# A change to a kernel

A Trainium2 kernel in Tile for eight cores. Each change is traced through the code before it is run; then its result is given, and at the end why.

## The inputs

From the reference program:

~~~python
kernel_name = 'mk_xattn_ffn_d1_seqx_r2_380688'
~~~

The reference program's inputs, by name, type and shape, before any split over the cores:

~~~text
x: bfloat16 [8, 512, 1024]
ctx_512: bfloat16 [8, 512, 256]
L0_ffn_select_weight: bfloat16 [8, 1024, 8]
L0_ffn_select_mean_diff: bfloat16 [8, 1024]
L0_ffn_imp_center: bfloat16 [8]
L0_ffn_imp_slope: bfloat16 [8]
L0_ffn_lora_update: bfloat16 [8, 1024, 8]
L0_ffn_lora_degen: bfloat16 [8, 1024, 8]
L0_ffn_bias_w: bfloat16 [8, 1024]
L0_ffn_debias_w: bfloat16 [8, 1024]
~~~

## The kernel

This version passes the check below.

~~~python
import concourse.bass as bass
from concourse import mybir
BF = mybir.dt.bfloat16
F32 = mybir.dt.float32
ALU = mybir.AluOpType
ACTF = mybir.ActivationFunctionType
AX = mybir.AxisListType
QC = 4
TC = 4
E = 1024
EPS = 1e-5
SCALE = 1.0 / (32.0 ** 0.5)
def input_shard_spec():
    s = (("core_a", "core_b", "hbm"), None, None)
    return {"x": s, "ctx_512": s}
def kernel(tc, ins, outs):
    nc = tc.nc
    x, ctx = ins["x"], ins["ctx_512"]
    out = outs[0]
    from contextlib import ExitStack
    st = ExitStack()
    const = st.enter_context(tc.sbuf_pool(name="const", bufs=1))
    work = st.enter_context(tc.sbuf_pool(name="work", bufs=2))
    ptp = st.enter_context(tc.sbuf_pool(name="ptp", bufs=4))
    ps_s = st.enter_context(tc.psum_pool(name="ps_s", bufs=3))
    ps_o = st.enter_context(tc.psum_pool(name="ps_o", bufs=1))
    ps_m = st.enter_context(tc.psum_pool(name="ps_m", bufs=1))
    x_sb = const.tile([128, QC, E], BF, name="x_sb")
    c_sb = const.tile([128, TC, 256], BF, name="c_sb")
    nc.sync.dma_start(out=x_sb[:, 0, :], in_=x[0, 0:128, :])
    nc.scalar.dma_start(out=c_sb[:], in_=ctx[0].rearrange("(p c) e -> p c e", p=128))
    for qc in range(1, QC):
        nc.sync.dma_start(out=x_sb[:, qc, :], in_=x[0, qc * 128:(qc + 1) * 128, :])
    w_raw = const.tile([128, 8, 64], BF, name="w_raw")
    u_raw = const.tile([128, 8, 64], BF, name="u_raw")
    g_raw = const.tile([128, 8, 64], BF, name="g_raw")
    m_raw = const.tile([128, 8, 8], BF, name="m_raw")
    db_raw = const.tile([128, 8, 8], BF, name="db_raw")
    dgT = const.tile([72, E], BF, name="dgT")
    nc.sync.dma_start(out=w_raw[:], in_=ins["L0_ffn_select_weight"].ap().rearrange("n (p k) s -> p n (k s)", k=8))
    nc.sync.dma_start(out=u_raw[:], in_=ins["L0_ffn_lora_update"].ap().rearrange("n (p k) s -> p n (k s)", k=8))
    nc.sync.dma_start(out=g_raw[:], in_=ins["L0_ffn_lora_degen"].ap().rearrange("n (p k) s -> p n (k s)", k=8))
    nc.sync.dma_start(out=m_raw[:], in_=ins["L0_ffn_select_mean_diff"].ap().rearrange("n (p k) -> p n k", k=8))
    nc.sync.dma_start(out=db_raw[:], in_=ins["L0_ffn_debias_w"].ap().rearrange("n (p k) -> p n k", k=8))
    nc.sync.dma_start(out=dgT[64:72, :], in_=ins["L0_ffn_bias_w"][:, :])
    cen_b = const.tile([128, 8], BF, name="cen_b")
    slp_b = const.tile([128, 8], BF, name="slp_b")
    nc.sync.dma_start(out=cen_b[:], in_=ins["L0_ffn_imp_center"].ap().rearrange("(o n) -> o n", o=1).broadcast_to([128, 8]))
    nc.sync.dma_start(out=slp_b[:], in_=ins["L0_ffn_imp_slope"].ap().rearrange("(o n) -> o n", o=1).broadcast_to([128, 8]))
    ident = const.tile([128, 128], BF, name="ident")
    nc.gpsimd.memset(ident[:], 1.0)
    nc.gpsimd.affine_select(out=ident[:], in_=ident[:], compare_op=ALU.is_equal, fill=0.0, base=0,
                            pattern=[[-1, 128]], channel_multiplier=1)
    mhalf = const.tile([128, 4], F32, name="mhalf")
    nc.gpsimd.memset(mhalf[:], -0.5)
    prio = const.tile([128, 8], F32, name="prio")
    nc.gpsimd.iota(prio[:], pattern=[[-1, 8]], base=8, channel_multiplier=0, allow_small_or_imprecise_dtypes=True)
    v_sb = const.tile([128, TC, 8, 33], BF, name="v_sb")
    nc.gpsimd.memset(v_sb[:], 1.0)
    nc.gpsimd.tensor_copy(v_sb[:, :, :, 0:32], c_sb[:].rearrange("p c (k d) -> p c k d", d=32))
    kT = const.tile([128, 2, TC, 128], BF, name="kT")
    for half in range(2):
        pk = ps_m.tile([128, TC, 128], BF, tag="m", name="pk")
        for t in range(TC):
            nc.tensor.transpose(pk[:, t, :], c_sb[:, t, half * 128:(half + 1) * 128], ident[:])
        nc.scalar.copy(kT[:, half], pk[:])
    def layernorm(src, nchunk, dst, perm=False):
        mv = work.tile([128, 4, 2], F32, tag="mv", name="mv")
        for i in range(nchunk):
            stt = work.tile([128, 2, 6], F32, tag="bst", name="bst")
            for hf in range(2):
                nc.vector.bn_stats(out=stt[:, hf, :], in_=src[i][:, hf * 512:(hf + 1) * 512])
            nc.vector.bn_aggr(out=mv[:, i, :], in_=stt[:])
        ve = work.tile([128, 4], F32, tag="ve", name="ve")
        nc.vector.tensor_scalar_add(ve[:, 0:nchunk], mv[:, 0:nchunk, 1], EPS)
        rs = work.tile([128, 4], F32, tag="rs", name="rs")
        nc.gpsimd.tensor_tensor(out=rs[:, 0:nchunk], in0=ve[:, 0:nchunk], in1=mhalf[:, 0:nchunk], op=ALU.pow)
        for i in range(nchunk):
            v = (lambda a: a.rearrange("p (h v g d) -> p h g v d", v=4, g=4, d=32)) if perm else (lambda a: a)
            d = dst[i].rearrange("p (h g v d) -> p h g v d", v=4, g=4, d=32) if perm else dst[i]
            nc.vector.tensor_scalar(out=d, in0=v(src[i]), scalar1=mv[:, i, 0:1], scalar2=rs[:, i:i + 1],
                                    op0=ALU.subtract, op1=ALU.mult)
        return mv, rs
    qT = const.tile([128, QC, 8, 128], BF, name="qT")
    def prep_q(chunks):
        qs = [work.tile([128, E], BF, tag="q", name="q") for _ in chunks]
        layernorm([x_sb[:, c, :] for c in chunks], len(chunks), [q[:] for q in qs], perm=True)
        for q, c in zip(qs, chunks):
            pq = ps_m.tile([128, 8, 128], BF, tag="m", name="pq")
            for j in range(8):
                nc.tensor.transpose(pq[:, j, :], q[:, j * 128:(j + 1) * 128], ident[:])
            nc.vector.tensor_copy(qT[:, c], pq[:])
    wall = const.tile([128, 8, 8, 17], BF, name="wall")
    cst = const.tile([128, 8, 17], F32, name="cst")
    def prep_ffn():
        nc.gpsimd.tensor_copy(wall[:, :, :, 0:8], w_raw[:].rearrange("p n (k s) -> p k n s", s=8))
        nc.gpsimd.tensor_copy(wall[:, :, :, 8], m_raw[:].rearrange("p n k -> p k n"))
        nc.gpsimd.tensor_copy(wall[:, :, :, 9:17], u_raw[:].rearrange("p n (k s) -> p k n s", s=8))
        pc = ps_m.tile([128, 8, 17], F32, tag="m", name="pc")
        for n in range(8):
            for k in range(8):
                nc.tensor.matmul(pc[:, n, 0:9], lhsT=m_raw[:, n, k:k + 1].broadcast_to([128, 128]),
                                 rhs=wall[:, k, n, 0:9], start=(k == 0), stop=(k == 7))
        for n in range(8):
            for k in range(8):
                nc.tensor.matmul(pc[:, n, 9:17], lhsT=db_raw[:, n, k:k + 1].broadcast_to([128, 128]),
                                 rhs=wall[:, k, n, 9:17], start=(k == 0), stop=(k == 7))
        nc.vector.tensor_copy(cst[:], pc[:])
        pd = ps_m.tile([64, 8, 128], BF, tag="m", name="pd")
        gal = const.tile([128, 8, 64], BF, name="gal")
        nc.gpsimd.tensor_copy(gal[:].rearrange("p k (n h) -> p k n h", h=8), g_raw[:].rearrange("p n (k h) -> p k n h", h=8))
        for k in range(8):
            nc.tensor.transpose(pd[:, k, :], gal[:, k, :], ident[:])
        nc.vector.tensor_copy(dgT[0:64, :].rearrange("p (q k) -> p k q", k=8), pd[:])
    x2 = [const.tile([128, E], F32, name=f"x2_{i}") for i in range(QC)]
    def attention(qc):
        pending = []
        o_t = [None]
        def pv(pt, heads, slot0, po):
            for hs, (half, kvl, g) in enumerate(heads):
                kv = half * 4 + kvl
                for t in range(TC):
                    nc.tensor.matmul(po[:, slot0 + hs, :], lhsT=pt[:, hs, t * 128:(t + 1) * 128],
                                     rhs=v_sb[:, t, kv, :], start=(t == 0), stop=(t == TC - 1))
        for half in range(2):
            for gp in range(2):
                po = ps_o.tile([128, 8, 33], F32, tag="o", name="po")
                for gi in range(2):
                    g = gp * 2 + gi
                    for pr in range(2):
                        heads = [(half, pr * 2 + i, g) for i in range(2)]
                        sc = ps_s.tile([128, 2, 512], F32, tag="s", name="sc")
                        for t in range(TC):
                            for hs, (h_, kvl, g_) in enumerate(heads):
                                b = kvl * 32
                                nc.tensor.matmul(sc[:, hs, t * 128:(t + 1) * 128],
                                                 lhsT=kT[b:b + 32, half, t, :],
                                                 rhs=qT[b:b + 32, qc, half * 4 + g, :],
                                                 start=True, stop=True, tile_position=(b, 0))
                        pt = ptp.tile([128, 2, 512], BF, tag="pt", name="pt")
                        nc.scalar.activation(out=pt[:], in_=sc[:], func=ACTF.Exp, scale=SCALE)
                        pv(pt, heads, gi * 4 + pr * 2, po)
                rc = work.tile([128, 8], F32, tag="rc", name="rc")
                nc.vector.reciprocal(rc[:], po[:, :, 32])
                on = work.tile([128, 8, 32], F32, tag="on", name="on")
                nc.vector.tensor_tensor(out=on[:], in0=po[:, :, 0:32],
                                        in1=rc[:].unsqueeze(2).broadcast_to([128, 8, 32]), op=ALU.mult)
                def fv(ap):
                    return ap.rearrange("p (h k g d) -> p h g k d", h=2, k=4, g=4)[:, half, gp * 2:gp * 2 + 2]
                nc.gpsimd.tensor_tensor(out=fv(x2[qc][:]), in0=fv(x_sb[:, qc, :]),
                                        in1=on[:].rearrange("p (g k) d -> p g k d", g=2), op=ALU.add)
    gather = const.tile([128, 8, QC, E], BF, name="gather")
    def ffn(qc):
        h = work.tile([128, E], BF, tag="h", name="h")
        mv, rs = layernorm([x2[qc][:]], 1, [h[:]])
        ph = ps_m.tile([128, 8, 128], BF, tag="m", name="ph")
        hv = h[:].rearrange("p (q k) -> p q k", k=8)
        for k in range(8):
            nc.tensor.transpose(ph[:, k, :], hv[:, :, k], ident[:])
        hT = work.tile([128, 8, 128], BF, tag="hT", name="hT")
        nc.vector.tensor_copy(hT[:], ph[:])
        pr = ps_m.tile([128, 8, 17], F32, tag="m", name="pr")
        for k in range(8):
            nc.tensor.matmul(pr[:].rearrange("p n s -> p (n s)"), lhsT=hT[:, k, :],
                             rhs=wall[:, k].rearrange("p n s -> p (n s)"), start=(k == 0), stop=(k == 7))
        hh = work.tile([128, 1], F32, tag="hh", name="hh")
        nc.vector.scalar_tensor_tensor(out=hh[:], in0=rs[:, 0:1], scalar=rs[:, 0:1], in1=mv[:, 0, 1:2],
                                       op0=ALU.mult, op1=ALU.mult)
        nc.vector.tensor_scalar_mul(hh[:], hh[:], float(E))
        df = work.tile([128, 8, 8], F32, tag="df", name="df")
        nc.vector.tensor_tensor(out=df[:], in0=pr[:, :, 0:8], in1=cst[:, :, 0:8], op=ALU.subtract)
        den = work.tile([128, 8], F32, tag="den", name="den")
        nc.vector.scalar_tensor_tensor(out=den[:], in0=pr[:, :, 8], scalar=-2.0, in1=cst[:, :, 8],
                                       op0=ALU.mult, op1=ALU.add)
        za = work.tile([128, 8, 8], F32, tag="za", name="za")
        nc.vector.tensor_tensor(out=za[:], in0=pr[:, :, 9:17], in1=cst[:, :, 9:17], op=ALU.subtract)
        nc.vector.tensor_scalar_add(den[:], den[:], hh[:, 0:1])
        nc.vector.tensor_tensor(out=df[:], in0=df[:], in1=df[:], op=ALU.mult)
        num = work.tile([128, 8], F32, tag="num", name="num")
        nc.vector.tensor_reduce(out=num[:], in_=df[:], axis=AX.X, op=ALU.add)
        nc.vector.reciprocal(den[:], den[:])
        nc.vector.tensor_tensor(out=num[:], in0=num[:], in1=den[:], op=ALU.mult)
        nc.vector.tensor_tensor(out=num[:], in0=num[:], in1=cen_b[:], op=ALU.subtract)
        nc.vector.tensor_tensor(out=num[:], in0=num[:], in1=slp_b[:], op=ALU.mult)
        ez = work.tile([128, 8], F32, tag="ez", name="ez")
        nc.scalar.activation(out=ez[:], in_=num[:], func=ACTF.Exp, scale=-1.0)
        gt = work.tile([128, 8], F32, tag="gt", name="gt")
        nc.vector.tensor_scalar_add(gt[:], ez[:], 1.0)
        nc.vector.reciprocal(gt[:], gt[:])
        gm = work.tile([128, 1], F32, tag="gm", name="gm")
        nc.vector.tensor_reduce(out=gm[:], in_=gt[:], axis=AX.X, op=ALU.max)
        oh = work.tile([128, 8], F32, tag="oh", name="oh")
        nc.vector.scalar_tensor_tensor(out=oh[:], in0=gt[:], scalar=gm[:, 0:1], in1=prio[:],
                                       op0=ALU.is_equal, op1=ALU.mult)
        cm = work.tile([128, 1], F32, tag="cm", name="cm")
        nc.vector.tensor_reduce(out=cm[:], in_=oh[:], axis=AX.X, op=ALU.max)
        nc.vector.tensor_scalar(out=oh[:], in0=oh[:], scalar1=cm[:, 0:1], scalar2=gm[:, 0:1],
                                op0=ALU.is_equal, op1=ALU.mult)
        z = work.tile([128, 72], BF, tag="z", name="z")
        nc.vector.tensor_tensor(out=z[:, 0:64].rearrange("p (n s) -> p n s", s=8), in0=za[:],
                                in1=oh[:].unsqueeze(2).broadcast_to([128, 8, 8]), op=ALU.mult)
        nc.vector.tensor_copy(z[:, 64:72], oh[:])
        pz = ps_m.tile([72, 128], BF, tag="m", name="pz")
        nc.tensor.transpose(pz[:], z[:], ident[:])
        zT = work.tile([72, 128], BF, tag="zT", name="zT")
        nc.vector.tensor_copy(zT[:], pz[:])
        om = work.tile([128, 1], F32, tag="om", name="om")
        nc.vector.tensor_scalar(out=om[:], in0=gm[:], scalar1=-1.0, scalar2=1.0, op0=ALU.mult, op1=ALU.add)
        nc.vector.scalar_tensor_tensor(out=x2[qc][:], in0=h[:], scalar=om[:, 0:1], in1=x2[qc][:],
                                       op0=ALU.mult, op1=ALU.add)
        y = work.tile([128, E], BF, tag="y", name="y")
        for hf in range(2):
            sl = slice(hf * 512, (hf + 1) * 512)
            pf = ps_m.tile([128, 512], F32, tag="m", name="pf")
            nc.tensor.matmul(pf[:], lhsT=zT[:], rhs=dgT[:, sl], start=True, stop=True)
            nc.vector.tensor_tensor(out=y[:, sl], in0=pf[:], in1=x2[qc][:, sl], op=ALU.add)
        with tc.collective(replica_groups=[list(range(8))], shared_outs=[gather[:, :, qc, :]], sems=1) as cc:
            (recv,) = cc.sems
            inc = cc.remote_dma_broadcast_einops(gather[:, :, qc, :], y[:], remote_sem=recv, repeat="R p f -> S p R f")
            cc.wait_inc(recv, inc, acquire=[gather[:, :, qc, :]])
        nc.sync.dma_start(out=out[:, qc * 128:(qc + 1) * 128, :].rearrange("r p f -> p r f"), in_=gather[:, :, qc, :])
    prep_q([0])
    prep_q([1, 2, 3][:2])
    prep_q([3])
    prep_ffn()
    for qc in range(QC):
        attention(qc)
        ffn(qc)
    st.close()
~~~

## The check

Each version is built for the chip and then run in the instruction-level simulator with its race detector on. The run must end, and the outputs must be finite and agree with the reference within bounds. A version can fail by a data race, a semaphore race, a deadlock, NaN or inf, wrong values, a read of memory that it has not written, or a refusal by the build. The simulator fills memory that was never written with NaN and refuses most reads of bytes that still belong to an earlier tile. Tile gives a tile its slot at its first write; tiles of one tag take their slots in the order in which the code first writes them, while other ready work may be reordered; a deadlock over slots is found when the kernel is built.

## Change 1, to the kernel above

~~~diff
--- before.py
+++ after.py
@@ -1,23 +1,29 @@
+from contextlib import ExitStack
 import concourse.bass as bass
 from concourse import mybir
+from concourse.kernels.custom_comms.operand import get_peer_info
+from concourse.libnrt import ArmIdentity
 BF = mybir.dt.bfloat16
 F32 = mybir.dt.float32
 ALU = mybir.AluOpType
 ACTF = mybir.ActivationFunctionType
 AX = mybir.AxisListType
-QC = 4
-TC = 4
+ET = mybir.EngineType
 E = 1024
 EPS = 1e-5
 SCALE = 1.0 / (32.0 ** 0.5)
+CHUNKS = [(0, 1), (128, 1), (256, 1), (384, 2), (448, 4), (480, 4)]
 def input_shard_spec():
     s = (("core_a", "core_b", "hbm"), None, None)
     return {"x": s, "ctx_512": s}
+def chip(arm):
+    base = int(arm) - int(arm) % 8
+    by_rank = {a.logical % 8: a.pa for a in (ArmIdentity(base + j, n=512) for j in range(8))}
+    return [by_rank[r] for r in range(8)]
 def kernel(tc, ins, outs):
     nc = tc.nc
     x, ctx = ins["x"], ins["ctx_512"]
     out = outs[0]
-    from contextlib import ExitStack
     st = ExitStack()
     const = st.enter_context(tc.sbuf_pool(name="const", bufs=1))
     work = st.enter_context(tc.sbuf_pool(name="work", bufs=2))
@@ -25,148 +31,252 @@
     ps_s = st.enter_context(tc.psum_pool(name="ps_s", bufs=3))
     ps_o = st.enter_context(tc.psum_pool(name="ps_o", bufs=1))
     ps_m = st.enter_context(tc.psum_pool(name="ps_m", bufs=1))
-    x_sb = const.tile([128, QC, E], BF, name="x_sb")
-    c_sb = const.tile([128, TC, 256], BF, name="c_sb")
-    nc.sync.dma_start(out=x_sb[:, 0, :], in_=x[0, 0:128, :])
-    nc.scalar.dma_start(out=c_sb[:], in_=ctx[0].rearrange("(p c) e -> p c e", p=128))
-    for qc in range(1, QC):
-        nc.sync.dma_start(out=x_sb[:, qc, :], in_=x[0, qc * 128:(qc + 1) * 128, :])
-    w_raw = const.tile([128, 8, 64], BF, name="w_raw")
-    u_raw = const.tile([128, 8, 64], BF, name="u_raw")
-    g_raw = const.tile([128, 8, 64], BF, name="g_raw")
-    m_raw = const.tile([128, 8, 8], BF, name="m_raw")
-    db_raw = const.tile([128, 8, 8], BF, name="db_raw")
+    x_sb = [const.tile([128, E], BF, name=f"x_sb{i}") for i in range(4)]
+    c_sb = const.tile([128, 4, 256], BF, name="c_sb")
+    nc.sync.dma_start(out=x_sb[0][:, 0:512], in_=x[0, 0:128, 0:512])
+    nc.scalar.dma_start(out=x_sb[0][:, 512:1024], in_=x[0, 0:128, 512:1024])
+    nc.sync.dma_start(out=c_sb[:], in_=ctx[0].rearrange("(p c) e -> p c e", p=128))
+    for qc in range(1, 4):
+        nc.sync.dma_start(out=x_sb[qc][:], in_=x[0, qc * 128:(qc + 1) * 128, :])
+    w_raw = const.tile([128, 8, 4, 16], BF, name="w_raw")
+    u_raw = const.tile([128, 8, 4, 16], BF, name="u_raw")
+    g_raw = const.tile([128, 8, 4, 16], BF, name="g_raw")
+    mdb = const.tile([16, E], BF, name="mdb")
     dgT = const.tile([72, E], BF, name="dgT")
-    nc.sync.dma_start(out=w_raw[:], in_=ins["L0_ffn_select_weight"].ap().rearrange("n (p k) s -> p n (k s)", k=8))
-    nc.sync.dma_start(out=u_raw[:], in_=ins["L0_ffn_lora_update"].ap().rearrange("n (p k) s -> p n (k s)", k=8))
-    nc.sync.dma_start(out=g_raw[:], in_=ins["L0_ffn_lora_degen"].ap().rearrange("n (p k) s -> p n (k s)", k=8))
-    nc.sync.dma_start(out=m_raw[:], in_=ins["L0_ffn_select_mean_diff"].ap().rearrange("n (p k) -> p n k", k=8))
-    nc.sync.dma_start(out=db_raw[:], in_=ins["L0_ffn_debias_w"].ap().rearrange("n (p k) -> p n k", k=8))
+    nc.sync.dma_start(out=mdb[0:8, :], in_=ins["L0_ffn_select_mean_diff"][:, :])
+    nc.sync.dma_start(out=mdb[8:16, :], in_=ins["L0_ffn_debias_w"][:, :])
+    for t_, nm in ((w_raw, "L0_ffn_select_weight"), (u_raw, "L0_ffn_lora_update"), (g_raw, "L0_ffn_lora_degen")):
+        for n in range(8):
+            nc.sync.dma_start(out=t_[:, n], in_=ins[nm].ap()[n].rearrange("(j p b) s -> p j (b s)", j=4, b=2))
     nc.sync.dma_start(out=dgT[64:72, :], in_=ins["L0_ffn_bias_w"][:, :])
     cen_b = const.tile([128, 8], BF, name="cen_b")
     slp_b = const.tile([128, 8], BF, name="slp_b")
     nc.sync.dma_start(out=cen_b[:], in_=ins["L0_ffn_imp_center"].ap().rearrange("(o n) -> o n", o=1).broadcast_to([128, 8]))
     nc.sync.dma_start(out=slp_b[:], in_=ins["L0_ffn_imp_slope"].ap().rearrange("(o n) -> o n", o=1).broadcast_to([128, 8]))
+    xres = []
+    for ci, (t0, s) in enumerate(CHUNKS):
+        if s == 1:
+            xres.append(x_sb[ci])
+            continue
+        n, fs = 128 // s, E // s
+        xr = const.tile([128, fs], BF, name=f"xr{ci}")
+        for i in range(s):
+            nc.sync.dma_start(out=xr[i * n:(i + 1) * n, :], in_=x[0, t0:t0 + n, i * fs:(i + 1) * fs])
+        xres.append(xr)
     ident = const.tile([128, 128], BF, name="ident")
     nc.gpsimd.memset(ident[:], 1.0)
     nc.gpsimd.affine_select(out=ident[:], in_=ident[:], compare_op=ALU.is_equal, fill=0.0, base=0,
                             pattern=[[-1, 128]], channel_multiplier=1)
-    mhalf = const.tile([128, 4], F32, name="mhalf")
+    mhalf = const.tile([128, 1], F32, name="mhalf")
     nc.gpsimd.memset(mhalf[:], -0.5)
+    kTz = const.tile([128, 2, 4, 4, 128], BF, name="kTz")
+    nc.gpsimd.memset(kTz[:, 0], 0.0)
+    v_sb = const.tile([128, 4, 8, 33], BF, name="v_sb")
+    nc.gpsimd.memset(v_sb[:], 1.0)
+    nc.gpsimd.memset(kTz[:, 1], 0.0)
+    nc.gpsimd.tensor_copy(v_sb[:, :, :, 0:32], c_sb[:].rearrange("p c (k d) -> p c k d", d=32))
+    qT = [const.tile([128, 8, 128], BF, name=f"qT{i}") for i in range(4)]
+    def rstd(ve):
+        rs = work.tile([128, 1], F32, tag="rs", name="rs")
+        nc.gpsimd.tensor_tensor(out=rs[:], in0=ve[:], in1=mhalf[:], op=ALU.pow)
+        return rs
+    def prep_q(c):
+        stt = work.tile([128, 2, 6], F32, tag="bst", name="bst")
+        for hf in range(2):
+            nc.vector.bn_stats(out=stt[:, hf, :], in_=x_sb[c][:, hf * 512:(hf + 1) * 512])
+        mv = work.tile([128, 2], F32, tag="mv", name="mv")
+        nc.vector.bn_aggr(out=mv[:], in_=stt[:])
+        ve = work.tile([128, 1], F32, tag="ve", name="ve")
+        nc.vector.tensor_scalar_add(ve[:], mv[:, 1:2], EPS)
+        rs = rstd(ve)
+        yield
+        for half in range(2):
+            q = work.tile([128, 4, 4, 32], BF, tag="q", name="q")
+            nc.vector.tensor_scalar(
+                out=q[:].rearrange("p g v d -> p v g d"),
+                in0=x_sb[c][:, half * 512:(half + 1) * 512].rearrange("p (v g d) -> p v g d", v=4, g=4),
+                scalar1=mv[:, 0:1], scalar2=rs[:, 0:1], op0=ALU.subtract, op1=ALU.mult)
+            pq = ps_m.tile([128, 4, 128], BF, tag="m", name="pq")
+            for g in range(4):
+                nc.tensor.transpose(pq[:, g, :], q[:, g].rearrange("p v d -> p (v d)"), ident[:])
+            nc.vector.tensor_copy(qT[c][:, half * 4:half * 4 + 4, :], pq[:])
+            yield
+    def prep_k(half, copy):
+        pk = ps_m.tile([128, 4, 128], BF, tag="m", name="pk")
+        for t in range(4):
+            nc.tensor.transpose(pk[:, t, :], c_sb[:, t, half * 128:(half + 1) * 128], ident[:])
+        for kvl in range(4):
+            copy(kTz[kvl * 32:kvl * 32 + 32, half, kvl], pk[kvl * 32:kvl * 32 + 32])
+    wall = const.tile([128, 8, 8, 17], BF, name="wall")
+    cst = const.tile([128, 8, 17], F32, name="cst")
+    blk = {}
+    def prep_ffn():
+        for n in range(8):
+            nc.gpsimd.tensor_copy(wall[:, :, n, 0:8].rearrange("p (j b) s -> p j b s", b=2),
+                                  w_raw[:, n].rearrange("p j (b s) -> p j b s", b=2))
+        yield
+        pm = ps_m.tile([128, 8, 16], BF, tag="m", name="pm")
+        mv_ = mdb[:].rearrange("n (j p b) -> n j b p", j=4, b=2)
+        for kb in range(8):
+            nc.tensor.transpose(pm[:, kb, :], mv_[:, kb // 2, kb % 2, :], ident[0:16, 0:16])
+        mdT = const.tile([128, 8, 16], BF, name="mdT")
+        nc.vector.tensor_copy(mdT[:], pm[:])
+        nc.gpsimd.tensor_copy(wall[:, :, :, 8], mdT[:, :, 0:8])
+        yield
+        for n in range(8):
+            nc.gpsimd.tensor_copy(wall[:, :, n, 9:17].rearrange("p (j b) s -> p j b s", b=2),
+                                  u_raw[:, n].rearrange("p j (b s) -> p j b s", b=2))
+        msk = const.tile([16, 8, 17], F32, name="msk")
+        nc.gpsimd.memset(msk[:], 1.0)
+        nc.gpsimd.affine_select(out=msk[:, :, 0:9], in_=msk[:, :, 0:9], compare_op=ALU.is_equal, fill=0.0, base=0,
+                                pattern=[[-1, 8], [0, 9]], channel_multiplier=1)
+        nc.gpsimd.affine_select(out=msk[:, :, 9:17], in_=msk[:, :, 9:17], compare_op=ALU.is_equal, fill=0.0, base=-8,
+                                pattern=[[-1, 8], [0, 8]], channel_multiplier=1)
+        ones16 = const.tile([16, 128], F32, name="ones16")
+        nc.gpsimd.memset(ones16[:], 1.0)
+        yield
+        pc = ps_m.tile([16, 8, 17], F32, tag="m", name="pc")
+        for kb in range(8):
+            nc.tensor.matmul(pc[:].rearrange("p n s -> p (n s)"), lhsT=mdT[:, kb, :],
+                             rhs=wall[:, kb].rearrange("p n s -> p (n s)"), start=(kb == 0), stop=(kb == 7))
+        cm = const.tile([16, 8, 17], F32, name="cm")
+        nc.vector.tensor_tensor(out=cm[:], in0=pc[:], in1=msk[:], op=ALU.mult)
+        yield
+        pb = ps_m.tile([128, 8, 17], F32, tag="m", name="pb")
+        nc.tensor.matmul(pb[:].rearrange("p n s -> p (n s)"), lhsT=ones16[:], rhs=cm[:].rearrange("p n s -> p (n s)"),
+                         start=True, stop=True)
+        nc.vector.tensor_copy(cst[:], pb[:])
+        yield
+        gal = const.tile([128, 8, 64], BF, name="gal")
+        for n in range(8):
+            nc.gpsimd.tensor_copy(gal[:, :, n * 8:n * 8 + 8].rearrange("p (j b) h -> p j b h", b=2),
+                                  g_raw[:, n].rearrange("p j (b h) -> p j b h", b=2))
+        pd = ps_m.tile([64, 8, 128], BF, tag="m", name="pd")
+        for kb in range(8):
+            nc.tensor.transpose(pd[:, kb, :], gal[:, kb, :], ident[:])
+        nc.vector.tensor_copy(dgT[0:64, :].rearrange("h (j p b) -> h j b p", j=4, b=2),
+                              pd[:].rearrange("h (j b) p -> h j b p", b=2))
+        for s in (2, 4):
+            n = 128 // s
+            b = const.tile([128, 128], F32, name=f"blk{s}")
+            nc.gpsimd.memset(b[:], 0.0)
+            for dl in range(-(s - 1), s):
+                nc.gpsimd.affine_select(out=b[:], in_=b[:], compare_op=ALU.not_equal, fill=1.0 / s, base=dl * n,
+                                        pattern=[[-1, 128]], channel_multiplier=1)
+            blk[s] = b
+        yield
     prio = const.tile([128, 8], F32, name="prio")
     nc.gpsimd.iota(prio[:], pattern=[[-1, 8]], base=8, channel_multiplier=0, allow_small_or_imprecise_dtypes=True)
-    v_sb = const.tile([128, TC, 8, 33], BF, name="v_sb")
-    nc.gpsimd.memset(v_sb[:], 1.0)
-    nc.gpsimd.tensor_copy(v_sb[:, :, :, 0:32], c_sb[:].rearrange("p c (k d) -> p c k d", d=32))
-    kT = const.tile([128, 2, TC, 128], BF, name="kT")
-    for half in range(2):
-        pk = ps_m.tile([128, TC, 128], BF, tag="m", name="pk")
-        for t in range(TC):
-            nc.tensor.transpose(pk[:, t, :], c_sb[:, t, half * 128:(half + 1) * 128], ident[:])
-        nc.scalar.copy(kT[:, half], pk[:])
-    def layernorm(src, nchunk, dst, perm=False):
-        mv = work.tile([128, 4, 2], F32, tag="mv", name="mv")
-        for i in range(nchunk):
-            stt = work.tile([128, 2, 6], F32, tag="bst", name="bst")
-            for hf in range(2):
-                nc.vector.bn_stats(out=stt[:, hf, :], in_=src[i][:, hf * 512:(hf + 1) * 512])
-            nc.vector.bn_aggr(out=mv[:, i, :], in_=stt[:])
-        ve = work.tile([128, 4], F32, tag="ve", name="ve")
-        nc.vector.tensor_scalar_add(ve[:, 0:nchunk], mv[:, 0:nchunk, 1], EPS)
-        rs = work.tile([128, 4], F32, tag="rs", name="rs")
-        nc.gpsimd.tensor_tensor(out=rs[:, 0:nchunk], in0=ve[:, 0:nchunk], in1=mhalf[:, 0:nchunk], op=ALU.pow)
-        for i in range(nchunk):
-            v = (lambda a: a.rearrange("p (h v g d) -> p h g v d", v=4, g=4, d=32)) if perm else (lambda a: a)
-            d = dst[i].rearrange("p (h g v d) -> p h g v d", v=4, g=4, d=32) if perm else dst[i]
-            nc.vector.tensor_scalar(out=d, in0=v(src[i]), scalar1=mv[:, i, 0:1], scalar2=rs[:, i:i + 1],
-                                    op0=ALU.subtract, op1=ALU.mult)
-        return mv, rs
-    qT = const.tile([128, QC, 8, 128], BF, name="qT")
-    def prep_q(chunks):
-        qs = [work.tile([128, E], BF, tag="q", name="q") for _ in chunks]
-        layernorm([x_sb[:, c, :] for c in chunks], len(chunks), [q[:] for q in qs], perm=True)
-        for q, c in zip(qs, chunks):
-            pq = ps_m.tile([128, 8, 128], BF, tag="m", name="pq")
-            for j in range(8):
-                nc.tensor.transpose(pq[:, j, :], q[:, j * 128:(j + 1) * 128], ident[:])
-            nc.vector.tensor_copy(qT[:, c], pq[:])
-    wall = const.tile([128, 8, 8, 17], BF, name="wall")
-    cst = const.tile([128, 8, 17], F32, name="cst")
-    def prep_ffn():
-        nc.gpsimd.tensor_copy(wall[:, :, :, 0:8], w_raw[:].rearrange("p n (k s) -> p k n s", s=8))
-        nc.gpsimd.tensor_copy(wall[:, :, :, 8], m_raw[:].rearrange("p n k -> p k n"))
-        nc.gpsimd.tensor_copy(wall[:, :, :, 9:17], u_raw[:].rearrange("p n (k s) -> p k n s", s=8))
-        pc = ps_m.tile([128, 8, 17], F32, tag="m", name="pc")
-        for n in range(8):
-            for k in range(8):
-                nc.tensor.matmul(pc[:, n, 0:9], lhsT=m_raw[:, n, k:k + 1].broadcast_to([128, 128]),
-                                 rhs=wall[:, k, n, 0:9], start=(k == 0), stop=(k == 7))
-        for n in range(8):
-            for k in range(8):
-                nc.tensor.matmul(pc[:, n, 9:17], lhsT=db_raw[:, n, k:k + 1].broadcast_to([128, 128]),
-                                 rhs=wall[:, k, n, 9:17], start=(k == 0), stop=(k == 7))
-        nc.vector.tensor_copy(cst[:], pc[:])
-        pd = ps_m.tile([64, 8, 128], BF, tag="m", name="pd")
-        gal = const.tile([128, 8, 64], BF, name="gal")
-        nc.gpsimd.tensor_copy(gal[:].rearrange("p k (n h) -> p k n h", h=8), g_raw[:].rearrange("p n (k h) -> p k n h", h=8))
-        for k in range(8):
-            nc.tensor.transpose(pd[:, k, :], gal[:, k, :], ident[:])
-        nc.vector.tensor_copy(dgT[0:64, :].rearrange("p (q k) -> p k q", k=8), pd[:])
-    x2 = [const.tile([128, E], F32, name=f"x2_{i}") for i in range(QC)]
-    def attention(qc):
-        pending = []
-        o_t = [None]
-        def pv(pt, heads, slot0, po):
-            for hs, (half, kvl, g) in enumerate(heads):
-                kv = half * 4 + kvl
-                for t in range(TC):
-                    nc.tensor.matmul(po[:, slot0 + hs, :], lhsT=pt[:, hs, t * 128:(t + 1) * 128],
-                                     rhs=v_sb[:, t, kv, :], start=(t == 0), stop=(t == TC - 1))
-        for half in range(2):
-            for gp in range(2):
-                po = ps_o.tile([128, 8, 33], F32, tag="o", name="po")
-                for gi in range(2):
-                    g = gp * 2 + gi
-                    for pr in range(2):
-                        heads = [(half, pr * 2 + i, g) for i in range(2)]
-                        sc = ps_s.tile([128, 2, 512], F32, tag="s", name="sc")
-                        for t in range(TC):
-                            for hs, (h_, kvl, g_) in enumerate(heads):
-                                b = kvl * 32
-                                nc.tensor.matmul(sc[:, hs, t * 128:(t + 1) * 128],
-                                                 lhsT=kT[b:b + 32, half, t, :],
-                                                 rhs=qT[b:b + 32, qc, half * 4 + g, :],
-                                                 start=True, stop=True, tile_position=(b, 0))
-                        pt = ptp.tile([128, 2, 512], BF, tag="pt", name="pt")
-                        nc.scalar.activation(out=pt[:], in_=sc[:], func=ACTF.Exp, scale=SCALE)
-                        pv(pt, heads, gi * 4 + pr * 2, po)
-                rc = work.tile([128, 8], F32, tag="rc", name="rc")
-                nc.vector.reciprocal(rc[:], po[:, :, 32])
-                on = work.tile([128, 8, 32], F32, tag="on", name="on")
-                nc.vector.tensor_tensor(out=on[:], in0=po[:, :, 0:32],
-                                        in1=rc[:].unsqueeze(2).broadcast_to([128, 8, 32]), op=ALU.mult)
-                def fv(ap):
-                    return ap.rearrange("p (h k g d) -> p h g k d", h=2, k=4, g=4)[:, half, gp * 2:gp * 2 + 2]
-                nc.gpsimd.tensor_tensor(out=fv(x2[qc][:]), in0=fv(x_sb[:, qc, :]),
-                                        in1=on[:].rearrange("p (g k) d -> p g k d", g=2), op=ALU.add)
-    gather = const.tile([128, 8, QC, E], BF, name="gather")
-    def ffn(qc):
-        h = work.tile([128, E], BF, tag="h", name="h")
-        mv, rs = layernorm([x2[qc][:]], 1, [h[:]])
-        ph = ps_m.tile([128, 8, 128], BF, tag="m", name="ph")
-        hv = h[:].rearrange("p (q k) -> p q k", k=8)
-        for k in range(8):
-            nc.tensor.transpose(ph[:, k, :], hv[:, :, k], ident[:])
-        hT = work.tile([128, 8, 128], BF, tag="hT", name="hT")
+    NCH = len(CHUNKS)
+    x2 = [const.tile([128, E // s], F32, name=f"x2_{ci}") for ci, (t0, s) in enumerate(CHUNKS)]
+    gat = [const.tile([128, 8, E // s], BF, name=f"gat{ci}") for ci, (t0, s) in enumerate(CHUNKS)]
+    bst2 = [const.tile([128, 4 // s, 6], F32, name=f"bst2_{ci}") for ci, (t0, s) in enumerate(CHUNKS)]
+    class Round:
+        def __init__(self, ci, off, left):
+            self.ci, self.off, self.left, self.po = ci, off, left, None
+    def units():
+        for ci, (t0, s) in enumerate(CHUNKS):
+            if s == 1:
+                for half in range(2):
+                    for kp in range(2):
+                        r = Round(ci, half * 512 + kp * 256, 4)
+                        for kvl in (2 * kp, 2 * kp + 1):
+                            for gp in range(2):
+                                yield ci, r, half, [kvl], gp * 2, 2
+            elif s == 2:
+                for kp in range(2):
+                    r = Round(ci, kp * 256, 4)
+                    for half in range(2):
+                        for kvl in (2 * kp, 2 * kp + 1):
+                            yield ci, r, half, [kvl], 0, 4
+            else:
+                r = Round(ci, 0, 4)
+                for half in range(2):
+                    for kp in range(2):
+                        yield ci, r, half, [2 * kp, 2 * kp + 1], 0, 4
+    def qk_exp(u):
+        ci, r, half, kvls, g0, ng = u
+        t0, s = CHUNKS[ci]
+        n = 128 // s
+        qc, off = t0 // 128, t0 % 128
+        sc = ps_s.tile([128, len(kvls), 4, ng, n], F32, tag="s", name="sc")
+        for ki, kvl in enumerate(kvls):
+            for t in range(4):
+                nc.tensor.matmul(sc[:, ki, t], lhsT=kTz[:, half, kvl, t, :],
+                                 rhs=qT[qc][:, half * 4 + g0:half * 4 + g0 + ng, off:off + n], start=True, stop=True)
+        pt = ptp.tile([128, len(kvls), 4, ng, n], BF, tag="pt", name="pt")
+        nc.scalar.activation(out=pt[:].rearrange("p a b c d -> p (a b c d)"),
+                             in_=sc[:].rearrange("p a b c d -> p (a b c d)"), func=ACTF.Exp, scale=SCALE)
+        return pt
+    def pv(u, pt):
+        ci, r, half, kvls, g0, ng = u
+        t0, s = CHUNKS[ci]
+        n = 128 // s
+        if r.po is None:
+            r.po = ps_o.tile([128, 8, 33], F32, tag="o", name="po")
+        for ki, kvl in enumerate(kvls):
+            part = {1: 0, 2: half, 4: half * 2 + kvl // 2}[s]
+            for gi in range(ng):
+                slot = (kvl % 2) * 4 + g0 + gi
+                for t in range(4):
+                    nc.tensor.matmul(r.po[part * n:part * n + n, slot, :], lhsT=pt[:, ki, t, gi, :],
+                                     rhs=v_sb[:, t, half * 4 + kvl, :], start=(t == 0), stop=(t == 3),
+                                     tile_position=(0, part * n))
+        r.left -= 1
+        if r.left == 0:
+            rc = work.tile([128, 8], F32, tag="rc", name="rc")
+            nc.vector.reciprocal(rc[:], r.po[:, :, 32])
+            on = work.tile([128, 8, 32], F32, tag="on", name="on")
+            nc.vector.tensor_tensor(out=on[:], in0=r.po[:, :, 0:32],
+                                    in1=rc[:].unsqueeze(2).broadcast_to([128, 8, 32]), op=ALU.mult)
+            eng = nc.vector if s == 4 else nc.gpsimd
+            eng.tensor_tensor(out=x2[ci][:, r.off:r.off + 256], in0=xres[ci][:, r.off:r.off + 256],
+                              in1=on[:].rearrange("p k d -> p (k d)"), op=ALU.add)
+            nc.vector.bn_stats(out=bst2[ci][:, r.off // 256, :], in_=x2[ci][:, r.off:r.off + 256])
+    def ffn(ci, cc):
+        t0, s = CHUNKS[ci]
+        n, fs, nb = 128 // s, E // s, 8 // s
+        mv = work.tile([128, 2], F32, tag="mv2", name="mv2")
+        nc.vector.bn_aggr(out=mv[:], in_=bst2[ci][:])
+        ve = work.tile([128, 1], F32, tag="ve2", name="ve2")
+        if s == 1:
+            mean = mv[:, 0:1]
+            nc.vector.tensor_scalar_add(ve[:], mv[:, 1:2], EPS)
+        else:
+            nc.vector.scalar_tensor_tensor(out=mv[:, 1:2], in0=mv[:, 0:1], scalar=mv[:, 0:1], in1=mv[:, 1:2],
+                                           op0=ALU.mult, op1=ALU.add)
+            pmv = ps_m.tile([128, 2], F32, tag="m", name="pmv")
+            nc.tensor.matmul(pmv[:], lhsT=blk[s][:], rhs=mv[:], start=True, stop=True)
+            mvc = work.tile([128, 2], F32, tag="mvc", name="mvc")
+            nc.vector.tensor_copy(mvc[:], pmv[:])
+            mean = mvc[:, 0:1]
+            nc.vector.scalar_tensor_tensor(out=ve[:], in0=mvc[:, 0:1], scalar=mvc[:, 0:1], in1=mvc[:, 1:2],
+                                           op0=ALU.mult, op1=ALU.subtract)
+            nc.vector.tensor_scalar(out=ve[:], in0=ve[:], scalar1=-1.0, scalar2=EPS, op0=ALU.mult, op1=ALU.add)
+        rs = rstd(ve)
+        yield
+        h = work.tile([128, fs], BF, tag="h", name="h")
+        nc.vector.tensor_scalar(out=h[:], in0=x2[ci][:], scalar1=mean, scalar2=rs[:, 0:1],
+                                op0=ALU.subtract, op1=ALU.mult)
+        hh = work.tile([128, 1], F32, tag="hh", name="hh")
+        nc.vector.reciprocal(hh[:], ve[:])
+        nc.vector.tensor_scalar(out=hh[:], in0=hh[:], scalar1=-E * EPS, scalar2=float(E), op0=ALU.mult, op1=ALU.add)
+        yield
+        ph = ps_m.tile([128, nb, 128], BF, tag="m", name="ph")
+        hv = h[:].rearrange("t (j p b) -> t j b p", p=128, b=2)
+        for lb in range(nb):
+            nc.tensor.transpose(ph[:, lb, :], hv[:, lb // 2, lb % 2, :], ident[:])
+        hT = work.tile([128, nb, 128], BF, tag="hT", name="hT")
         nc.vector.tensor_copy(hT[:], ph[:])
+        yield
         pr = ps_m.tile([128, 8, 17], F32, tag="m", name="pr")
-        for k in range(8):
-            nc.tensor.matmul(pr[:].rearrange("p n s -> p (n s)"), lhsT=hT[:, k, :],
-                             rhs=wall[:, k].rearrange("p n s -> p (n s)"), start=(k == 0), stop=(k == 7))
-        hh = work.tile([128, 1], F32, tag="hh", name="hh")
-        nc.vector.scalar_tensor_tensor(out=hh[:], in0=rs[:, 0:1], scalar=rs[:, 0:1], in1=mv[:, 0, 1:2],
-                                       op0=ALU.mult, op1=ALU.mult)
-        nc.vector.tensor_scalar_mul(hh[:], hh[:], float(E))
+        for kb in range(8):
+            src, lb = kb // nb, kb % nb
+            for i in range(s):
+                nc.tensor.matmul(pr[i * n:i * n + n].rearrange("p n s -> p (n s)"),
+                                 lhsT=hT[:, lb, src * n:src * n + n],
+                                 rhs=wall[:, kb].rearrange("p n s -> p (n s)"), start=(kb == 0), stop=(kb == 7),
+                                 tile_position=(0, i * n))
         df = work.tile([128, 8, 8], F32, tag="df", name="df")
         nc.vector.tensor_tensor(out=df[:], in0=pr[:, :, 0:8], in1=cst[:, :, 0:8], op=ALU.subtract)
         den = work.tile([128, 8], F32, tag="den", name="den")
@@ -184,11 +294,17 @@
         nc.vector.tensor_tensor(out=num[:], in0=num[:], in1=slp_b[:], op=ALU.mult)
         ez = work.tile([128, 8], F32, tag="ez", name="ez")
         nc.scalar.activation(out=ez[:], in_=num[:], func=ACTF.Exp, scale=-1.0)
+        yield
         gt = work.tile([128, 8], F32, tag="gt", name="gt")
         nc.vector.tensor_scalar_add(gt[:], ez[:], 1.0)
         nc.vector.reciprocal(gt[:], gt[:])
         gm = work.tile([128, 1], F32, tag="gm", name="gm")
         nc.vector.tensor_reduce(out=gm[:], in_=gt[:], axis=AX.X, op=ALU.max)
+        ab = work.tile([128, 2], F32, tag="ab", name="ab")
+        nc.gpsimd.tensor_scalar(out=ab[:, 0:1], in0=gm[:], scalar1=-1.0, scalar2=1.0, op0=ALU.mult, op1=ALU.add)
+        nc.gpsimd.tensor_scalar(out=h[:], in0=h[:], scalar1=ab[:, 0:1], scalar2=None, op0=ALU.mult)
+        base = work.tile([128, fs], F32, tag="base", name="base")
+        nc.gpsimd.tensor_tensor(out=base[:], in0=h[:], in1=x2[ci][:], op=ALU.add)
         oh = work.tile([128, 8], F32, tag="oh", name="oh")
         nc.vector.scalar_tensor_tensor(out=oh[:], in0=gt[:], scalar=gm[:, 0:1], in1=prio[:],
                                        op0=ALU.is_equal, op1=ALU.mult)
@@ -200,30 +316,70 @@
         nc.vector.tensor_tensor(out=z[:, 0:64].rearrange("p (n s) -> p n s", s=8), in0=za[:],
                                 in1=oh[:].unsqueeze(2).broadcast_to([128, 8, 8]), op=ALU.mult)
         nc.vector.tensor_copy(z[:, 64:72], oh[:])
-        pz = ps_m.tile([72, 128], BF, tag="m", name="pz")
-        nc.tensor.transpose(pz[:], z[:], ident[:])
-        zT = work.tile([72, 128], BF, tag="zT", name="zT")
+        yield
+        pz = ps_m.tile([72, n], BF, tag="m", name="pz")
+        nc.tensor.transpose(pz[:], z[0:n, :], ident[0:n, 0:n])
+        zT = work.tile([72, n], BF, tag="zT", name="zT")
         nc.vector.tensor_copy(zT[:], pz[:])
-        om = work.tile([128, 1], F32, tag="om", name="om")
-        nc.vector.tensor_scalar(out=om[:], in0=gm[:], scalar1=-1.0, scalar2=1.0, op0=ALU.mult, op1=ALU.add)
-        nc.vector.scalar_tensor_tensor(out=x2[qc][:], in0=h[:], scalar=om[:, 0:1], in1=x2[qc][:],
-                                       op0=ALU.mult, op1=ALU.add)
-        y = work.tile([128, E], BF, tag="y", name="y")
-        for hf in range(2):
-            sl = slice(hf * 512, (hf + 1) * 512)
-            pf = ps_m.tile([128, 512], F32, tag="m", name="pf")
-            nc.tensor.matmul(pf[:], lhsT=zT[:], rhs=dgT[:, sl], start=True, stop=True)
-            nc.vector.tensor_tensor(out=y[:, sl], in0=pf[:], in1=x2[qc][:, sl], op=ALU.add)
-        with tc.collective(replica_groups=[list(range(8))], shared_outs=[gather[:, :, qc, :]], sems=1) as cc:
-            (recv,) = cc.sems
-            inc = cc.remote_dma_broadcast_einops(gather[:, :, qc, :], y[:], remote_sem=recv, repeat="R p f -> S p R f")
-            cc.wait_inc(recv, inc, acquire=[gather[:, :, qc, :]])
-        nc.sync.dma_start(out=out[:, qc * 128:(qc + 1) * 128, :].rearrange("r p f -> p r f"), in_=gather[:, :, qc, :])
-    prep_q([0])
-    prep_q([1, 2, 3][:2])
-    prep_q([3])
-    prep_ffn()
-    for qc in range(QC):
-        attention(qc)
-        ffn(qc)
+        yield
+        y = gat[ci]
+        for c0 in range(0, fs, 512):
+            w = min(512, fs)
+            pf = ps_m.tile([128, w], F32, tag="m", name="pf")
+            for i in range(s):
+                nc.tensor.matmul(pf[i * n:i * n + n, :], lhsT=zT[:], rhs=dgT[:, i * fs + c0:i * fs + c0 + w],
+                                 start=True, stop=True, tile_position=(0, i * n))
+            nc.vector.tensor_tensor(out=y[:, 0, c0:c0 + w], in0=pf[:], in1=base[:, c0:c0 + w], op=ALU.add)
+            yield
+        for arm in tc.SwitchCoreId([ET.Pool], n=256):
+            rank = arm.logical % 8
+            pas = chip(arm)
+            if rank == 0:
+                cc.wait_entry_barrier(synchronizes=[y[:, 1:8, :]])
+                cc.wait_inc(cc.sems[ci], sum(get_peer_info(pas[r], pas[0]).peer_dma_mask.bit_count()
+                                             for r in range(1, 8)), acquire=[y[:, 1:8, :]])
+            else:
+                p = get_peer_info(arm.pa, pas[0])
+                cc.remote_dma(y[:, rank, :], y[:, 0, :], remote_sem=cc.sems[ci], pid=p.peer_pid,
+                              routing_id=p.peer_routing_id, dma_engine_mask=p.peer_dma_mask)
+        for arm in tc.SwitchCoreId([ET.SP], n=256):
+            if arm.logical % 8 == 0:
+                for i in range(s):
+                    nc.sync.dma_start(out=out[:, t0:t0 + n, i * fs:(i + 1) * fs].rearrange("r t f -> t r f"),
+                                      in_=y[i * n:i * n + n, :, :])
+        yield
+    with tc.collective(replica_groups=[list(range(8))], shared_outs=[g[:, 1:8, :] for g in gat], sems=NCH) as cc:
+        bg = []
+        def step(k=1):
+            for _ in range(k):
+                while bg:
+                    try:
+                        next(bg[0])
+                        break
+                    except StopIteration:
+                        bg.pop(0)
+        pq0 = prep_q(0)
+        next(pq0)
+        prep_k(0, nc.scalar.copy)
+        for _ in pq0:
+            pass
+        prep_k(1, nc.vector.tensor_copy)
+        bg += [prep_q(1), prep_ffn(), prep_q(2), prep_q(3)]
+        us = list(units())
+        D = 2
+        pts = []
+        last = {}
+        for k, u in enumerate(us):
+            last[u[0]] = k
+        for k in range(len(us) + D):
+            if k < len(us):
+                pts.append(qk_exp(us[k]))
+            if k >= D:
+                pv(us[k - D], pts[k - D])
+                ci = us[k - D][0]
+                if last[ci] == k - D:
+                    bg.append(ffn(ci, cc))
+            step(1)
+        while bg:
+            step()
     st.close()
~~~

### Trace

1. The diff, in order.
   - Imports `get_peer_info` and `ArmIdentity`; adds `CHUNKS` (six token chunks, s = 1,1,1,2,4,4) and `chip(arm)`.
   - Loads: `x_sb` becomes four tiles. `w_raw`, `u_raw`, `g_raw` are loaded per n with feature = j*256+2p+b. `mdb` holds 16 rows. `xr3..5` hold folded residuals.
   - `kTz` is zero-padded per kv head; `qT` becomes four tiles. `prep_q`, `prep_k`, `prep_ffn` become staged code on PSUM tag "m".
   - `units`, `qk_exp`, `pv` use tags "s", "pt", "o". `ffn` becomes a folded generator.
   - The broadcast becomes a gather to rank 0 in one collective with six semaphores, and rank 0 alone stores.
   - A driver loop mixes attention units with background steps.

2. PSUM space. `sc` is `[128, len(kvls), 4, ng, n]`: s=1 gives 1*4*2*128 = 1024 fp32, s=2 gives 1*4*4*64 = 1024, s=4 gives 2*4*4*32 = 1024. That is 4 KiB, two banks, times three buffers: six banks. `po` is 8*33*4 = 1056 bytes, one bank. The largest "m" tiles are `ph`, `pd` and `pf` at 2048 bytes, one bank. The total is eight. Each score matmul writes ng*n = 256 (s=4: 128) fp32, so none crosses a bank.

3. Is `qT[c]` written before its read in code order? `bg` is first-in first-out. `prep_q(1)` takes steps k=0..2, `prep_ffn` with six yields takes 3..8, `prep_q(2)` 9..11, `prep_q(3)` 12..14. A chunk with s=1 has 2*2*2*2 = 16 units, so chunk 1 starts at k=16, chunk 2 at 32, chunk 3 at 48, chunk 4 at 56, chunk 5 at 60. Chunk 0 uses `qT[0]`, finished before the loop. `ffn(0)` is appended at k=17, after `blk`, `cst`, `wall` and `dgT` are traced. Every first read follows its write.

4. Score arithmetic. `kTz[:, half, kvl, t]` is zero except on partitions kvl*32..+32, which `prep_k` fills from the same partitions of `pk`. Both halves are memset earlier. `q` is laid out (g, v, d), so a transpose puts (v d) on partitions; the 128-row contraction keeps only v = kvl. `qT` columns `off:off+n` are 0:64, 64:96 and 96:128 for chunks 3, 4, 5. The values equal the old 32-row products.

5. PV placement. Could a `start` clear another open group? Each slot runs t=0..3 before the next slot starts, so only one group is open on its quadrants. For s=2 the output starts at partition 0 or 64, for s=4 at 0, 32, 64, 96, and `tile_position=(0, part * n)` matches. The Trainium skill's PSUM page confines the cleared bits to the bank and the quadrants written, and the data stay. Round counts: s=1 has four units of two slots; s=2 has four of four slots over two parts; s=4 has four of eight. All 128 by 8 slots are written before `reciprocal`. Feature kvl*128+g*32+d matches slot (kvl%2)*4+g plus `r.off`.

6. Constants. `pc` row m against column (n,s) is masked to p=n for s 0:9 and p=n+8 for 9:17 (`base=-8`). `ones16` sums sixteen rows into all 128. That gives mean·W, mean·mean and debias·U, as before. `wall[..., 8]` and 9:17 are traced before `pc`. `dgT` scatters with h j b p, the same feature order as `gal`. The permutation is consistent in `mdb`, `wall`, `hv` and `dgT`.

7. Folded statistics, chunk 4: bn_stats over 256 elements, mean and mean²+var averaged by `blk` = 1/4 where p-f is a multiple of 32. `ve` = -(mean²-Ex²)+EPS. `hh` = E - E*EPS/ve equals E*var/(var+EPS). With s=1 four equal blocks go straight to `bn_aggr`. Correct.

8. `pr` interleaves s open groups in one bank, kb outside and i inside. For s=4, i=0..3 occupy four different quadrants; for s=2, two pairs. The skill says that groups in different quadrants are independent. kb=5 with nb=2 takes src=2, lb=1: features 512+..., right. `pf` writes i*n rows likewise; K=72, M=n. All row positions are 0, so no two row tiles meet in a bank.

9. Slots and deadlock. "m" has one buffer, but each tile is consumed in the stage that makes it, and background stages run in sequence. `pt` has four slots with at most three alive. `po` of a round is read out before the next round's first write is traced. The `work` tags span at most one background generator each, with two buffers. No cycle appears.

10. In-place `h` scaling on GpSimd follows the PE transposes in code; this write-after-read is between named tiles, so it is tracked. Scaled `h` is rounded to bf16 once more, a small error before `base`. GpSimd operands `h`, `ab`, `gm`, `x2`, `on` are all SBUF; none is PSUM.

11. Gather. Ranks 1..7 send `y[:, 0, :]` into rank 0's `y[:, rank, :]`, each to its own slot, on `cc.sems[ci]`, one semaphore per chunk. Rank 0 waits for the sum of `peer_dma_mask.bit_count()` over r=1..7, the same masks that the senders pass, if `chip(arm)[rank]` equals `arm.pa`. Can another chunk satisfy the wait? No, the semaphores are distinct. Slots 1..7 of `gat` have no local writer, slot 0 has only the DVE add, and the SP store reads after `acquire=[y[:, 1:8, :]]`.

12. Does a sender wait for rank 0's entry? Only rank 0 prints `wait_entry_barrier`; the earlier broadcast printed none at all and still had peers. Whether `remote_dma` carries that wait is not in the printed lines. `ArmIdentity(..., n=512)` against `n=256` is likewise left out. No waiting cycle arises, because senders never wait for a later chunk of rank 0.

13. Only rank 0 stores `out`, where every core did before. The sum of its stores covers tokens 0..511 and all features for eight r. Which cores' copies are compared is not printed.

14. Space: `gat` totals 16*3+8+4+4 = 64 KiB, the old `gather` size; the other growth is small.

15. Weighing: layouts, PSUM groups, trace order and slots all close. The riskiest new access is the remote write into `y[:, rank, :]`, closed by one semaphore per chunk with a matching count and the `acquire`. What stays open is the sender's entry ordering and the single storing core. The forecast is a pass.

Verdict before the run: it passes the check (chance of passing: 75 in 100).

### Result

The version passed the check.

## Why change 1 passed

A near version deadlocked:

~~~text
concourse.bass_interp.DeadlockException: Deadlock detected!
Tile pmv_2545 (needed by I-2546, InstMatmult from kernel.py::249) is waiting for a slot of tag 'm' of pool 'ps_m' (bufs=1); all of that tag's slots are held by pr_2475.
If the tiles on a line above must be live at the same time, raise bufs= for their tag or give some of them another tag.
Core 0, ins I-2548, InstTensorCopy from kernel.py::251 deadlocked waiting for instruction I-2546, InstMatmult from kernel.py::249 to complete in instruction I-2548
Core 0, ins I-2549, InstTensorScalarPtr from kernel.py::253 deadlocked waiting for instruction I-2548, InstTensorCopy from kernel.py::251 to complete in instruction I-2549
[cut]
~~~

From that version to this one:

~~~diff
--- before.py
+++ after.py
@@ -278,5 +278,4 @@
                                  rhs=wall[:, kb].rearrange("p n s -> p (n s)"), start=(kb == 0), stop=(kb == 7),
                                  tile_position=(0, i * n))
-        yield
         df = work.tile([128, 8, 8], F32, tag="df", name="df")
         nc.vector.tensor_tensor(out=df[:], in0=pr[:, :, 0:8], in1=cst[:, :, 0:8], op=ALU.subtract)
@@ -380,5 +379,5 @@
                 ci = us[k - D][0]
                 if last[ci] == k - D:
-                    bg.insert(0, ffn(ci, cc))
+                    bg.append(ffn(ci, cc))
             step(1)
         while bg:
~~~

The likeliest break was tag "m" of `ps_m`, which has one buffer. `step` advances only `bg[0]`, so a generator may pause while its "m" tile still awaits a read, provided no other generator's "m" tile is first written in between.

In the near version a `yield` stood between the `pr` matmuls and `nc.vector.tensor_tensor(out=df[:], in0=pr[:, :, 0:8], ...)`, and `bg.insert(0, ffn(ci, cc))` could put a newer `ffn` ahead of a paused one. The newer one's `pmv` then needed the slot while the reads of `pr` came later in code order. The message says exactly this: `pmv_2545` waits for a slot of tag 'm', "all of that tag's slots are held by pr_2475". By count of the driver's steps, chunk 3's `ffn`, inserted at k=57, paused at `pr` after its fourth step at k=60, and chunk 4's was inserted ahead of it at k=61: chunk 4 has only four units.

Here both differ. With that `yield` gone, `df`, `den` and `za` read `pr` in the stage that writes it, and every other "m" tile is likewise read before its stage yields. `bg.append` also lets a running generator finish first. `append` alone appears enough. Dropping the `yield` alone does not: with `insert`, chunk 5's `h` would be the third of a two-buffer tag while the `h` tiles of chunks 3 and 4 still await their scaling (neither was run separately). The deciding rule, that a tag's tiles take slots in code order of first write, is stated under "The check"; the message shows the wait that follows from it.

On a chip. No chip run of this version is shown, and a pass in the simulator leaves that open.

The trace in hindsight. The forecast was right. Step 9 decided it: "each tile is consumed in the stage that makes it" holds for all "m" tiles, and sequential background stages hold because of `append`. Step 9's count of three live `pt` tiles is right, and `prep_q(0)`, driven outside `bg`, ends before any background generator starts. Steps 12 and 13 rested on left-out lines: the sender's entry ordering and which cores' `out` is compared; the pass settles both for the simulator. Step 11's wait count is likewise confirmed; `wait_inc` there holds rank 0's later accesses to `y[:, 1:8, :]`, the SP store among them.

To carry over. When generators share a one-buffer PSUM tag, check that no yield separates a tile's write from its last read, and whether a newer generator can be queued ahead of a paused one.
